# A change to a kernel

A Trainium2 kernel in Tile for eight cores. Each change is traced through the code before it is run; then its result is given, and at the end why.

## The inputs

From the reference program:

~~~python
kernel_name = 'mk_xattn_seq_d2_seqx_r2_433d2f'
~~~

The reference program's inputs, by name, type and shape, before any split over the cores:

~~~text
x: bfloat16 [4, 1024, 512]
ctx_1024: bfloat16 [4, 1024, 512]
L0_xattn_Wq1: bfloat16 [16, 512, 32]
L0_xattn_Wk1: bfloat16 [16, 512, 32]
L0_xattn_Wv1: bfloat16 [16, 512, 32]
L0_xattn_Wq2: bfloat16 [16, 512, 32]
L0_xattn_Wk2: bfloat16 [16, 512, 32]
L0_xattn_Wv2: bfloat16 [16, 512, 32]
L0_xattn_ln1_g: bfloat16 [512]
L0_xattn_ln1_b: bfloat16 [512]
L0_xattn_ln2_g: bfloat16 [512]
L0_xattn_ln2_b: bfloat16 [512]
L0_xattn_ln3_g: bfloat16 [512]
L0_xattn_ln3_b: bfloat16 [512]
L0_xattn_fc1_w: bfloat16 [512, 512]
L0_xattn_fc1_b: bfloat16 [512]
L0_xattn_fc2_w: bfloat16 [512, 512]
L0_xattn_fc2_b: bfloat16 [512]
~~~

## The kernel

This version passes the check below.

~~~python
import numpy as np
import ml_dtypes
import concourse.bass as bass
import concourse.tile as tile
from concourse import mybir
from concourse.masks import make_identity
BF = mybir.dt.bfloat16
F32 = mybir.dt.float32
ALU = mybir.AluOpType
ACTF = mybir.ActivationFunctionType
AX = mybir.AxisListType
H, D, DK, S, B = 16, 512, 32, 1024, 4
EPS = 1e-5
NPT = 18
PVLAG = 8
GROUPS = [list(range(8))]
SCALE = 1.0 / np.sqrt(32.0)
def input_shard_spec():
    four = (("core_a", "core_b"), None, None)
    return {"x": four, "ctx_1024": four}
def _consts():
    p = np.arange(128)
    a = p % 64
    i = np.arange(64)
    diag = np.zeros((2, 128, 64), np.float32)
    tidx = np.zeros((2, 128, 8), np.float32)
    for c in range(2):
        lim = np.where(p < 64, 0, c - 1)
        diag[c] = (a[:, None] <= i[None, :] + lim[:, None])
        off = np.where(p < 64, c, 1 - c)
        tidx[c] = 128 * np.arange(8)[None, :] + 2 * a[:, None] + off[:, None]
    tidx2 = np.zeros((128, 8), np.float32)
    for cp in range(2):
        for m in range(4):
            tidx2[:, cp * 4 + m] = 256 * m + 2 * p + cp
    return diag.astype(ml_dtypes.bfloat16), tidx, tidx2
def kernel(tc, ins, outs):
    nc = tc.nc
    x, ctx = ins["x"], ins["ctx_1024"]
    W = {k: ins["L0_xattn_" + k] for k in (
        "Wq1", "Wk1", "Wv1", "Wq2", "Wk2", "Wv2", "ln1_g", "ln1_b", "ln2_g", "ln2_b",
        "ln3_g", "ln3_b", "fc1_w", "fc1_b", "fc2_w", "fc2_b")}
    out = outs[0]
    pid = nc.partition_id()
    par = nc.snap(pid % 2)
    bat = nc.snap(pid // 2)
    diag_np, tidx_np, tidx2_np = _consts()
    diag_d = nc.inline_tensor(diag_np, name="diagc")
    tidx_d = nc.inline_tensor(tidx_np, name="tidxc")
    tidx2_d = nc.inline_tensor(tidx2_np, name="tidx2c")
    from contextlib import ExitStack
    PE, ACT, DVE, POOL = (mybir.EngineType.PE, mybir.EngineType.Activation,
                          mybir.EngineType.DVE, mybir.EngineType.Pool)
    with ExitStack() as es:
        cp = es.enter_context(tc.tile_pool(name="const", bufs=1))
        big = es.enter_context(tc.tile_pool(name="big", bufs=1))
        stg = es.enter_context(tc.tile_pool(name="stg", bufs=3))
        ptp = es.enter_context(tc.tile_pool(name="pt", bufs=NPT))
        wk = es.enter_context(tc.tile_pool(name="wk", bufs=2))
        sm = es.enter_context(tc.tile_pool(name="sm", bufs=3))
        psp = es.enter_context(tc.tile_pool(name="ps", bufs=1, space=bass.MemoryType.PSUM))
        es.enter_context(tc.manual_schedule(engines={PE, ACT, DVE, POOL}))
        def bank(b, shape, dtype=F32):
            two = int(np.prod(shape[1:])) * (2 if dtype == BF else 4) > 2048
            return psp.tile(shape, dtype, name="bk%d%s" % (b, "w" if two else ""), offset=2048 * b)
        x_sb = big.tile([128, 8, D], BF, name="x_sb", tag="A")
        xv = x[0].rearrange("(j p two) d -> two p j d", p=64, two=2)
        nc.sync.dma_start(out=x_sb[0:64, :, :], in_=xv[bass.ds(par, 1)].squeeze(0))
        nc.scalar.dma_start(out=x_sb[64:128, :, :], in_=xv[bass.ds(1 - par, 1)].squeeze(0))
        def load_w(name, eng, pool, parts=((0, 16),)):
            t = pool.tile([128, H, 4, DK], BF, name="wst" if pool is stg else "w_" + name)
            wv = W[name].rearrange("h (p j) k -> p h (j k)", p=128)
            for a, b in parts:
                eng.dma_start(out=t[:, a:b].rearrange("p h j k -> p h (j k)"), in_=wv[:, a:b])
            return t
        def relayout(dst, src, h0, h1):
            nc.vector.tensor_copy(dst[:, :, 32 * h0:32 * h1].rearrange("p j (h k) -> p h j k", k=32), src[:, h0:h1])
        wk1n = load_w("Wk1", nc.sync, stg, ((0, 4), (4, 16)))
        wq1n = load_w("Wq1", nc.scalar, stg, ((0, 4), (4, 16)))
        wv1 = load_w("Wv1", nc.sync, big)
        x0T = cp.tile([128, 4], BF, name="x0T")
        nc.scalar.dma_start(out=x0T[:], in_=x[0, 0].rearrange("(p j) -> p j", p=128))
        diag = cp.tile([128, 64], BF, name="diag")
        nc.scalar.dma_start(out=diag[:], in_=diag_d[bass.ds(par, 1)].squeeze(0))
        tidx = cp.tile([128, 8], F32, name="tidx")
        nc.scalar.dma_start(out=tidx[:], in_=tidx_d[bass.ds(par, 1)].squeeze(0))
        xo = big.tile([128, 4, D], BF, name="xo")
        xov = x[0].rearrange("(m p two) d -> two p m d", p=128, two=2)
        nc.sync.dma_start(out=xo[:], in_=xov[bass.ds(par, 1)].squeeze(0))
        ctx_sb = big.tile([128, 2, 4, D], BF, name="ctx_sb")
        cv = ctx[0].rearrange("(m p two) d -> two p m d", p=128, two=2)
        for c in range(2):
            nc.sync.dma_start(out=ctx_sb[:, c], in_=cv[c])
        wk2n = load_w("Wk2", nc.sync, stg)
        wv2 = load_w("Wv2", nc.sync, big)
        wq2n = load_w("Wq2", nc.sync, stg)
        fcn = []
        for nme in ("fc1_w", "fc2_w"):
            t = stg.tile([128, 4, D], BF, name="wst")
            nc.sync.dma_start(out=t[:], in_=W[nme].rearrange("(c p) i -> p c i", p=128))
            fcn.append(t)
        tidx2 = cp.tile([128, 8], F32, name="tidx2")
        nc.sync.dma_start(out=tidx2[:], in_=tidx2_d[:, :])
        b1 = cp.tile([128, 4], BF, name="b1")
        nc.sync.dma_start(out=b1[:], in_=W["fc1_b"].rearrange("(c p) -> p c", p=128))
        bc = {}
        for nme in ("ln1_g", "ln1_b", "ln2_g", "ln2_b", "fc2_b", "ln3_g", "ln3_b"):
            t = cp.tile([128, D], BF, name="bc_" + nme)
            nc.sync.dma_start(out=t[:], in_=W[nme][:].partition_broadcast(128))
            bc[nme] = t
        ident = cp.tile([128, 128], BF, name="ident")
        make_identity(nc, ident[:])
        ones = cp.tile([128, 128], BF, name="ones")
        nc.vector.memset(ones[:], 1.0)
        mhalf = cp.tile([128, 1], F32, name="mhalf")
        nc.vector.memset(mhalf[:], -0.5)
        b1f = cp.tile([128, 4], F32, name="b1f")
        def vcopy(o, i):
            nc.vector.tensor_copy(o, i)
        def acopy(o, i):
            nc.scalar.copy(o, i)
        K1T = big.tile([128, 4, S], BF, name="K1T", tag="B")
        Q1T = big.tile([128, 4, 512], BF, name="Q1T")
        V1 = big.tile([128, 8, H, 33], BF, name="V1", tag="C")
        xT = big.tile([128, 4, S], BF, name="xT", tag="E")
        wk1 = big.tile([128, 4, H * DK], BF, name="wk1")
        wq1 = big.tile([128, 4, H * DK], BF, name="wq1")
        wk2 = big.tile([128, 4, H * DK], BF, name="wk2")
        wq2 = big.tile([128, 4, H * DK], BF, name="wq2")
        ctxT = big.tile([128, 4, S], BF, name="ctxT")
        dnx = [0]
        def dn(shape, dtype=F32):
            dnx[0] ^= 1
            return bank(6 + dnx[0], shape, dtype)
        def own_cols(k):
            return xT[:, k, :].rearrange("p (j two i) -> p j two i", two=2, i=64)[:, :, 0, :]
        def projT(dst, w, chunk, rhs_of_k, cpy, b=None):
            ps = dn([128, 512]) if b is None else bank(b, [128, 512])
            for k in range(4):
                nc.tensor.matmul(ps[:], w[:, k, 128 * chunk:128 * chunk + 128], rhs_of_k(k),
                                 start=(k == 0), stop=(k == 3))
            cpy(dst, ps[:])
        def k1_half(chunk, half, cpy=vcopy, b=None):
            projT(K1T[:, chunk, half * 512:(half + 1) * 512], wk1, chunk,
                  lambda k: xT[:, k, half * 512:(half + 1) * 512], cpy, b)
        def q1_all(chunk, cpy=vcopy, b=None):
            projT(Q1T[:, chunk, :], wq1, chunk, own_cols, cpy, b)
        def vproj(dst, w, src, t, cpy=vcopy, b=None):
            ps = dn([128, 512]) if b is None else bank(b, [128, 512])
            for k in range(4):
                nc.tensor.matmul(ps[:], src[:, k, t * 128:(t + 1) * 128], w[:, :, k, :], start=(k == 0), stop=(k == 3))
            cpy(dst[:, t, :, 0:32], ps[:].rearrange("p (h k) -> p h k", h=H))
        def block_q0(q0, name):
            bd = cp.tile([128, 4, 4], BF, name="bd_" + name)
            nc.vector.memset(bd[:], 0.0)
            for j in range(4):
                vcopy(bd[32 * j:32 * j + 32, :, j], q0[32 * j:32 * j + 32, :])
            return bd
        def row0_energy(ps, KT, bd, chs):
            for t in range(8):
                for i, ch in enumerate(chs):
                    nc.tensor.matmul(ps[:, t, 4 * i:4 * i + 4], KT[:, ch, t * 128:(t + 1) * 128],
                                     bd[:, ch, :], start=True, stop=True)
        def row0_count(ps, n, m1):
            nz = sm.tile([128, 8, H], F32, name="nz")[:, :, 0:n]
            nc.vector.tensor_scalar(nz, ps[:], 0.0, None, op0=ALU.not_equal)
            if m1 is not None:
                nc.vector.tensor_tensor(nz, nz, m1.unsqueeze(2).broadcast_to([128, 8, n]), op=ALU.mult)
            cnt = sm.tile([128, H], F32, name="cnt")[:, 0:n]
            nc.vector.tensor_reduce(cnt, nz.rearrange("p t h -> p h t"), axis=AX.X, op=ALU.add)
            cntb = sm.tile([128, H], BF, name="cntb")[:, 0:n]
            vcopy(cntb, cnt)
            return cntb
        def allsum(cntb, n, b=None):
            pl = dn([128, n]) if b is None else bank(b, [128, n])
            nc.tensor.matmul(pl[:], ones[:], cntb, start=True, stop=True)
            return pl
        def len_mask(pl, n, tix):
            ln = sm.tile([128, H], F32, name="ln")[:, 0:n]
            vcopy(ln, pl[:])
            vm = sm.tile([128, 8, H], F32, name="vm")[:, :, 0:n]
            nc.vector.tensor_tensor(vm, tix[:].unsqueeze(2).broadcast_to([128, 8, n]),
                                    ln.unsqueeze(1).broadcast_to([128, 8, n]), op=ALU.is_lt)
            return vm
        def mask_v(V, vm, h0, n):
            nc.gpsimd.tensor_tensor(V[:, :, h0:h0 + n, :], V[:, :, h0:h0 + n, :],
                                    vm.unsqueeze(3).broadcast_to([128, 8, n, 33]), op=ALU.mult)
        nc.gpsimd.memset(V1[:, :, :, 32], 1.0)
        for k in range(4):
            ps = bank((6, 7, 4, 5)[k], [128, S], BF)
            for j in range(8):
                nc.tensor.transpose(ps[:, j * 128:(j + 1) * 128], x_sb[:, j, k::4], ident[:])
            (acopy if k % 2 else vcopy)(xT[:, k, :], ps[:])
        relayout(wk1, wk1n, 0, 4)
        relayout(wq1, wq1n, 0, 4)
        k1_half(0, 0, acopy, 6)
        k1_half(0, 1, acopy, 4)
        q1_all(0, vcopy, 7)
        q0ps = bank(5, [128, 4])
        q0 = cp.tile([128, 4], BF, name="q0")
        bd1 = [None]
        relayout(wk1, wk1n, 4, 16)
        relayout(wq1, wq1n, 4, 16)
        m0 = cp.tile([128, 4], F32, name="m0")
        def do_q0():
            for ch in range(4):
                for k in range(4):
                    nc.tensor.matmul(q0ps[:, ch:ch + 1], wq1[:, k, 128 * ch:128 * ch + 128], x0T[:, k:k + 1],
                                     start=(k == 0), stop=(k == 3))
            vcopy(q0[:], q0ps[:])
            bd1[0] = block_q0(q0, "q1")
        def mask1_chain(ch):
            ps = dn([128, 8, 4])
            row0_energy(ps, K1T, bd1[0], [ch])
            cb = row0_count(ps, 4, None)
            yield
            pl = allsum(cb, 4)
            vm = len_mask(pl, 4, tidx)
            mask_v(V1, vm, 4 * ch, 4)
            yield
        def kq_gen(ch):
            for half in range(2):
                k1_half(ch, half)
                yield
            q1_all(ch)
            yield
            yield from mask1_chain(ch)
        def ctx_gen():
            for k in range(4):
                ps = dn([128, S], BF)
                for j in range(8):
                    nc.tensor.transpose(ps[:, j * 128:(j + 1) * 128], ctx_sb[:, j // 4, j % 4, k::4], ident[:])
                vcopy(ctxT[:, k, :], ps[:])
                if k == 1:
                    relayout(wk2, wk2n, 0, 16)
                yield
        K2T_box = []
        def k2_gen():
            K2T = big.tile([128, 4, S], BF, name="K2T", tag="A")
            K2T_box.append(K2T)
            for ch in range(4):
                for half in range(2):
                    projT(K2T[:, ch, half * 512:(half + 1) * 512], wk2, ch,
                          lambda k: ctxT[:, k, half * 512:(half + 1) * 512], vcopy)
                    yield
        fT = [big.tile([128, 4, D], BF, name="fT%d" % n) for n in range(2)]
        def fc_gen():
            relayout(wq2, wq2n, 0, 16)
            vcopy(b1f[:], b1[:])
            for n in range(2):
                for i in range(4):
                    ps = dn([128, 512], BF)
                    for o in range(4):
                        nc.tensor.transpose(ps[:, o * 128:(o + 1) * 128], fcn[n][:, o, i * 128:(i + 1) * 128], ident[:])
                    vcopy(fT[n][:, i, :], ps[:])
                    if i % 2:
                        yield
        def v1_gen():
            for t in range(8):
                vproj(V1, wv1, xT, t)
                if t == 3:
                    do_q0()
                yield
            yield from mask1_chain(0)
            nc.vector.tensor_reduce(m0[:], xo[:], axis=AX.X, op=ALU.max, apply_absolute_value=True)
            nc.vector.tensor_scalar(m0[:], m0[:], 0.0, None, op0=ALU.is_gt)
        def chain(*gs):
            for g in gs:
                yield from g
        def step(g, n=1):
            for _ in range(n):
                if next(g, "end") == "end":
                    return False
            return True
        z1 = big.tile([128, 4, D], F32, name="z1")
        Dall = big.tile([128, 2, 4, H], F32, name="Dall")
        pend = []
        pvt = {}
        def burst1(ch, j):
            w = 512 - 64 * j
            tiles = [bank(2 * p, [128, 2, 512]) for p in range(2)]
            for r in range(4):
                nc.tensor.matmul(tiles[r // 2][:, r % 2, 0:w], K1T[32 * r:32 * r + 32, ch, j * 128:(j + 1) * 128],
                                 Q1T[32 * r:32 * r + 32, ch, 64 * j:512], start=True, stop=True)
            pts = []
            for p in range(2):
                pt = ptp.tile([128, 2, 512], BF, name="pt")
                nc.scalar.activation(pt[:, :, 64 * j:512], tiles[p][:, :, 0:w], ACTF.Exp, scale=SCALE)
                nc.gpsimd.tensor_tensor(pt[:, :, 64 * j:64 * j + 64], pt[:, :, 64 * j:64 * j + 64],
                                        diag[:].unsqueeze(1).broadcast_to([128, 2, 64]), op=ALU.mult)
                if j % 2:
                    nc.gpsimd.memset(pt[:, :, 64 * j - 64:64 * j], 0.0)
                pts.append(pt)
            pend.append((ch, j, pts))
        def pv1(ch, j, pts):
            for p in range(2):
                if j == 0:
                    pvt[p] = bank(4 + p, [128, 4, 2, 33])
                pv = pvt[p]
                for m in range(j // 2, 4):
                    for h in range(2):
                        nc.tensor.matmul(pv[:, m, h, :], pts[p][:, h, m * 128:(m + 1) * 128],
                                         V1[:, j, 4 * ch + 2 * p + h, :],
                                         start=(j == 0 and m == 0 and h == 0), stop=(j == 7 and h == 1),
                                         skip_group_check=True)
            if j == 7:
                for p in range(2):
                    h0 = 4 * ch + 2 * p
                    pv = pvt[p]
                    vcopy(Dall[:, 0, :, h0:h0 + 2], pv[:, :, :, 32])
                    ri = sm.tile([128, 4, 2], F32, name="ri")
                    nc.vector.reciprocal(ri[:], Dall[:, 0, :, h0:h0 + 2])
                    nc.vector.tensor_tensor(ri[:], ri[:], m0[:].unsqueeze(2).broadcast_to([128, 4, 2]), op=ALU.mult)
                    nc.vector.tensor_tensor(
                        z1[:, :, 32 * h0:32 * h0 + 64].rearrange("p m (h k) -> p m h k", h=2),
                        pv[:, :, :, 0:32], ri[:].unsqueeze(3).broadcast_to([128, 4, 2, 32]), op=ALU.mult)
                c0 = 128 * ch
                eng = nc.vector if ch == 3 else nc.gpsimd
                eng.tensor_tensor(z1[:, :, c0:c0 + 128], z1[:, :, c0:c0 + 128], xo[:, :, c0:c0 + 128], op=ALU.add)
        bg = chain(v1_gen(), kq_gen(1), kq_gen(2), ctx_gen(), kq_gen(3), k2_gen(), fc_gen())
        counts = [3, 3, 3, 3, 2, 2, 2, 2] + [1] * 24
        need = 10 + 5 + 5 + 4 + 5 + 8 + 4 + 1
        done = sum(counts)
        LAG1 = 5
        for sl in range(32):
            burst1(sl // 8, sl % 8)
            n = counts[sl] + (1 if sl >= 8 and (sl - 8) < need - done else 0)
            step(bg, n)
            if len(pend) > LAG1:
                pv1(*pend.pop(0))
        while step(bg):
            pass
        while pend:
            pv1(*pend.pop(0))
        K2T = K2T_box[0]
        def ln_stats(y):
            st = sm.tile([128, 6], F32, name="st")
            nc.vector.bn_stats(st[:], y)
            mv = sm.tile([128, 2], F32, name="mv")
            nc.vector.bn_aggr(mv[:], st[:])
            nc.vector.tensor_scalar(mv[:, 1:2], mv[:, 1:2], EPS, None, op0=ALU.add)
            rs = sm.tile([128, 1], F32, name="rs")
            nc.gpsimd.tensor_tensor(rs[:], mv[:, 1:2], mhalf[:], op=ALU.pow)
            return mv, rs
        def ln_apply(o, y, mv, rs, g, b):
            nc.vector.scalar_tensor_tensor(y, y, mv[:, 0:1], bc[g][:], op0=ALU.subtract, op1=ALU.mult)
            nc.vector.scalar_tensor_tensor(o, y, rs[:], bc[b][:], op0=ALU.mult, op1=ALU.add)
        def transpose4(src_bf, strided, b):
            ps = bank(b, [128, 512], BF)
            for k in range(4):
                s = src_bf[:, k::4] if strided else src_bf[:, k * 128:(k + 1) * 128]
                nc.tensor.transpose(ps[:, k * 128:(k + 1) * 128], s, ident[:])
            return ps
        x1b = big.tile([128, 4, D], BF, name="x1b")
        mine = cp.tile([128, 8], BF, name="mine")
        m1o = cp.tile([128, 4], F32, name="m1o")
        Q2T = big.tile([128, 4, 512], BF, name="Q2T")
        V2 = big.tile([128, 8, H, 33], BF, name="V2", tag="E")
        nc.gpsimd.memset(V2[:, :, :, 32], 1.0)
        absj = wk.tile([128, D], BF, name="absj")
        def ln1(m):
            mv, rs = ln_stats(z1[:, m, :])
            ln_apply(x1b[:, m, :], z1[:, m, :], mv, rs, "ln1_g", "ln1_b")
            nc.scalar.activation(absj[:], x1b[:, m, :], ACTF.Abs, accum_out=m1o[:, m:m + 1])
        def q2_trans(m):
            ps = transpose4(x1b[:, m, :], True, 7)
            xt = wk.tile([128, 4, 128], BF, name="xt")
            acopy(xt[:], ps[:].rearrange("p (k t) -> p k t", k=4))
            return xt
        def q2_proj(m, xt):
            ps = bank(7, [128, 512])
            for ch in range(4):
                for k in range(4):
                    nc.tensor.matmul(ps[:, ch * 128:(ch + 1) * 128], wq2[:, k, 128 * ch:128 * ch + 128], xt[:, k, :],
                                     start=(k == 0), stop=(k == 3))
            acopy(Q2T[:, :, m * 128:(m + 1) * 128], ps[:].rearrange("p (c t) -> p c t", c=4))
        ln1(0)
        vproj(V2, wv2, ctxT, 0, acopy, 6)
        vproj(V2, wv2, ctxT, 1, acopy, 7)
        vproj(V2, wv2, ctxT, 2, acopy, 6)
        xt_ = q2_trans(0)
        ln1(1)
        vproj(V2, wv2, ctxT, 3, acopy, 6)
        q2_proj(0, xt_)
        extra = cp.tile([128, H], F32, name="extra")
        every = cp.tile([128, 8, 8], BF, name="every")
        def bubble_gen():
            ln1(2)
            xt = q2_trans(1)
            yield
            vproj(V2, wv2, ctxT, 4, vcopy, 6)
            q2_proj(1, xt)
            ln1(3)
            yield
            xt = q2_trans(2)
            vproj(V2, wv2, ctxT, 5, vcopy, 6)
            yield
            q2_proj(2, xt)
            nc.vector.tensor_scalar(m1o[:], m1o[:], 0.0, None, op0=ALU.is_gt)
            vcopy(mine[:, 0:4], m1o[:])
            vcopy(mine[:, 4:8], Q2T[:, :, 0])
            with tc.collective(replica_groups=GROUPS, shared_outs=[every[:]], sems=1) as cc:
                (recv,) = cc.sems
                inc = cc.remote_dma_broadcast_einops(every[:], mine[:], remote_sem=recv, repeat="R p f -> S p R f")
                cc.wait_inc(recv, inc, acquire=[every[:]])
            yield
            xt = q2_trans(3)
            vproj(V2, wv2, ctxT, 6, vcopy, 6)
            yield
            q2_proj(3, xt)
            vproj(V2, wv2, ctxT, 7, vcopy, 6)
            yield
            sel = cp.tile([128, 2, 8], BF, name="sel")
            vcopy(sel[:], every[:].rearrange("p (b c) f -> p b c f", c=2)[:, bass.ds(bat, 1)].squeeze(1))
            m1k = cp.tile([128, 8], F32, name="m1k")
            vcopy(m1k[:].rearrange("p (c m) -> p c m", c=2), sel[:, :, 0:4])
            bd2 = block_q0(sel[:, 0, 4:8], "q2")
            yield
            ps = bank(7, [128, 8, H])
            row0_energy(ps, K2T, bd2, range(4))
            cb = row0_count(ps, H, m1k[:])
            pl = allsum(cb, H, 6)
            vm2 = len_mask(pl, H, tidx2)
            kv = sm.tile([128, 8, H], F32, name="kv")
            nc.vector.tensor_tensor(kv[:], vm2, m1k[:].unsqueeze(2).broadcast_to([128, 8, H]), op=ALU.mult)
            for ch in range(4):
                mask_v(V2, kv[:, :, 4 * ch:4 * ch + 4], 4 * ch, 4)
            ex = sm.tile([128, 8, H], F32, name="ex")
            nc.vector.tensor_tensor(ex[:], vm2, kv[:], op=ALU.subtract)
            exc = sm.tile([128, H], F32, name="exc")
            nc.vector.tensor_reduce(exc[:], ex[:].rearrange("p t h -> p h t"), axis=AX.X, op=ALU.add)
            excb = sm.tile([128, H], BF, name="excb")
            vcopy(excb[:], exc[:])
            pse = allsum(excb[:], H, 7)
            vcopy(extra[:], pse[:])
            yield
        scr = [0]
        def next_sc(shape):
            t = bank(2 * (scr[0] % 3), shape)
            scr[0] += 1
            return t
        z2s = {}
        pv2t = [None]
        def burst2(m, ch, half, mid):
            tiles = [next_sc([128, 2, 4, 128]) for _ in range(2)]
            for tt in range(4):
                t = half * 4 + tt
                for r in range(4):
                    nc.tensor.matmul(tiles[r // 2][:, r % 2, tt, :], K2T[32 * r:32 * r + 32, ch, t * 128:(t + 1) * 128],
                                     Q2T[32 * r:32 * r + 32, ch, m * 128:(m + 1) * 128], start=True, stop=True)
            pts = []
            for p in range(2):
                pt = ptp.tile([128, 2, 4, 128], BF, name="pt")
                nc.scalar.activation(pt[:], tiles[p][:], ACTF.Exp, scale=SCALE)
                pts.append(pt)
                if p == 0:
                    for f in mid:
                        f()
            pend.append((m, ch, half, pts))
        def pv2(m, ch, half, pts):
            if ch % 2 == 0 and half == 0:
                pv2t[0] = bank(6, [128, 8, 33])
            pv = pv2t[0]
            for r in range(4):
                for tt in range(4):
                    t = half * 4 + tt
                    hh = 4 * (ch % 2) + r
                    nc.tensor.matmul(pv[:, hh, :], pts[r // 2][:, r % 2, tt, :], V2[:, t, 4 * ch + r, :],
                                     start=(hh == 0 and t == 0), stop=(t == 7), skip_group_check=True)
            if ch % 2 == 1 and half == 1:
                oc = ch // 2
                if oc == 0:
                    z2s[m] = wk.tile([128, D], F32, name="z2")
                z2 = z2s[m]
                po = wk.tile([128, 8, 33], F32, name="po")
                vcopy(po[:], pv[:])
                dsl = Dall[:, 1, m, 8 * oc:8 * oc + 8]
                nc.vector.tensor_tensor(dsl, po[:, :, 32], extra[:, 8 * oc:8 * oc + 8], op=ALU.add)
                ri = sm.tile([128, 8], F32, name="ri2")
                nc.vector.reciprocal(ri[:], dsl)
                nc.vector.tensor_scalar(ri[:], ri[:], m1o[:, m:m + 1], None, op0=ALU.mult)
                zz = z2[:, 256 * oc:256 * oc + 256]
                nc.vector.tensor_tensor(zz.rearrange("p (h k) -> p h k", h=8),
                                        po[:, :, 0:32], ri[:].unsqueeze(2).broadcast_to([128, 8, 32]), op=ALU.mult)
                nc.gpsimd.tensor_tensor(zz, zz, x1b[:, m, 256 * oc:256 * oc + 256], op=ALU.add)
                if oc == 1:
                    chains.append(post(m))
        chains = []
        mids = []
        gas = [big.tile([128, 8, D], BF, name="ga%d" % i, tag="BC"[i % 2]) for i in range(4)]
        def post(m):
            z2 = z2s[m]
            mv, rs = ln_stats(z2[:])
            x2 = wk.tile([128, D], BF, name="x2")
            ln_apply(x2[:], z2[:], mv, rs, "ln2_g", "ln2_b")
            yield
            x2b = wk.tile([128, D], BF, name="x2b")
            nc.gpsimd.tensor_scalar(x2b[:], bc["fc2_b"][:], m0[:, m:m + 1], None, op0=ALU.mult)
            nc.gpsimd.tensor_tensor(x2b[:], x2b[:], x2[:], op=ALU.add)
            yield
            ps = transpose4(x2, False, 7)
            xt = wk.tile([128, 4, 128], BF, name="xt")
            vcopy(xt[:], ps[:].rearrange("p (k t) -> p k t", k=4))
            yield
            ps = bank(7, [128, 512])
            for o in range(4):
                for i in range(4):
                    nc.tensor.matmul(ps[:, o * 128:(o + 1) * 128], fT[0][:, i, o * 128:(o + 1) * 128], xt[:, i, :],
                                     start=(i == 0), stop=(i == 3))
            hT = wk.tile([128, 4, 128], BF, name="hT")
            nc.vector.tensor_tensor(hT[:], ps[:].rearrange("p (o t) -> p o t", o=4),
                                    b1f[:].unsqueeze(2).broadcast_to([128, 4, 128]), op=ALU.add)
            nc.vector.tensor_scalar(hT[:], hT[:], 0.0, None, op0=ALU.max)
            yield
            ps2 = bank(7, [128, 512])
            for o in range(4):
                nc.tensor.matmul(ps2[:], hT[:, o, :], fT[1][:, o, :], start=(o == 0), stop=(o == 3))
            y3 = wk.tile([128, D], F32, name="y3")
            nc.vector.scalar_tensor_tensor(y3[:], ps2[:], m0[:, m:m + 1], x2b[:], op0=ALU.mult, op1=ALU.add)
            mv, rs = ln_stats(y3[:])
            x3 = wk.tile([128, D], BF, name="x3")
            ln_apply(x3[:], y3[:], mv, rs, "ln3_g", "ln3_b")
            yield
            yield
            ps = transpose4(x3, True, 7)
            xt3 = wk.tile([128, 4, 128], BF, name="xt3")
            vcopy(xt3[:], ps[:].rearrange("p (k t) -> p k t", k=4))
            yield
            s1 = next_sc([128, S])
            nm2 = sm.tile([128, 2], F32, name="nm2")
            for half in range(2):
                for k in range(4):
                    nc.tensor.matmul(s1[:, half * 512:(half + 1) * 512], xt3[:, k, :],
                                     ctxT[:, k, half * 512:(half + 1) * 512], start=(k == 0), stop=(k == 3))
            nm = sm.tile([128, 1], F32, name="nm")
            nc.vector.tensor_reduce(nm[:], s1[:], axis=AX.X, op=ALU.max, negate=True)
            pr = wk.tile([128, S], BF, name="pr")
            rsum = sm.tile([128, 1], F32, name="rsum")
            mids.append(lambda: nc.scalar.activation(pr[:], s1[:], ACTF.Exp, bias=nm[:], accum_out=rsum[:]))
            yield
            yield
            pst = bank(7, [128, S], BF)
            for t in range(8):
                nc.tensor.transpose(pst[:, t * 128:(t + 1) * 128], pr[:, t * 128:(t + 1) * 128], ident[:])
            pT = wk.tile([128, S], BF, name="pT")
            vcopy(pT[:], pst[:])
            yield
            ps3 = bank(7, [128, 512])
            for t in range(8):
                nc.tensor.matmul(ps3[:], pT[:, t * 128:(t + 1) * 128], ctx_sb[:, t // 4, t % 4, :],
                                 start=(t == 0), stop=(t == 7))
            rr = sm.tile([128, 1], F32, name="rr")
            nc.vector.reciprocal(rr[:], rsum[:])
            ob = wk.tile([128, D], BF, name="ob")
            nc.vector.scalar_tensor_tensor(ob[:], ps3[:], rr[:], x3[:], op0=ALU.mult, op1=ALU.add)
            ga = gas[m]
            with tc.collective(replica_groups=GROUPS, shared_outs=[ga[:]], sems=1) as cc:
                (recv,) = cc.sems
                inc = cc.remote_dma_broadcast_einops(ga[:], ob[:], remote_sem=recv, repeat="R p f -> S p R f")
                cc.wait_inc(recv, inc, acquire=[ga[:]])
            nc.sync.dma_start(out=out.rearrange("b (m p c) d -> m p b c d", p=128, c=2)[m],
                              in_=ga[:].rearrange("p (b c) d -> p b c d", c=2))
            yield
        bg = bubble_gen()
        for sl in range(32):
            mid, mids = mids, []
            burst2(sl // 8, (sl % 8) // 2, sl % 2, mid)
            if sl < 9:
                step(bg)
            lag = PVLAG if sl < 10 else max(1, PVLAG - (sl - 9))
            while len(pend) > lag:
                pv2(*pend.pop(0))
            chains = [c for c in chains if step(c)]
        while pend:
            pv2(*pend.pop(0))
        while chains:
            for f in mids:
                f()
            mids = []
            chains = [c for c in chains if step(c)]
~~~

## The check

Each version is built for the chip and then run in the instruction-level simulator with its race detector on. The run must end, and the outputs must be finite and agree with the reference within bounds. A version can fail by a data race, a semaphore race, a deadlock, NaN or inf, wrong values, a read of memory that it has not written, or a refusal by the build. The simulator fills memory that was never written with NaN and refuses most reads of bytes that still belong to an earlier tile. Tile gives a tile its slot at its first write; tiles of one tag take their slots in the order in which the code first writes them, while other ready work may be reordered; a deadlock over slots is found when the kernel is built. The race detector takes semaphore waits and drains, with what follows from them, as order. Queue order serves between TensorE's matmuls and transposes, except in the row-tile case below; on another engine it does not order a compute instruction's write after an earlier compute instruction's read, whatever the distance. It also counts as data races, when nothing orders them, two engines on one PSUM bank and 32-partition quadrant, reads included; two matmuls from different row tiles of one tiling mode into one bank and quadrant; and two Pool instructions in which different Q7 cores both read or both write the same 16 partitions, the cores being counted from each operand's start partition. A wait on an engine's compute instruction covers its earlier compute instructions. Most reads of SBUF or PSUM bytes last written under another tensor's name are refused, padding included.

## Change 1, to the kernel above

~~~diff
--- before.py
+++ after.py
@@ -15,6 +15,7 @@
 PVLAG = 8
 GROUPS = [list(range(8))]
 SCALE = 1.0 / np.sqrt(32.0)
+SAFE_LO, SAFE_HI = 1e-25, 1e30
 def input_shard_spec():
     four = (("core_a", "core_b"), None, None)
     return {"x": four, "ctx_1024": four}
@@ -33,7 +34,13 @@
     for cp in range(2):
         for m in range(4):
             tidx2[:, cp * 4 + m] = 256 * m + 2 * p + cp
-    return diag.astype(ml_dtypes.bfloat16), tidx, tidx2
+    tkey = np.zeros((3, S), np.float32)
+    tq = np.zeros((2, 128, 4), np.float32)
+    for c in range(2):
+        tkey[c] = tidx[c].T.reshape(-1)
+        tq[c] = 256 * np.arange(4)[None, :] + 2 * p[:, None] + c
+    tkey[2] = tidx2.T.reshape(-1)
+    return diag.astype(ml_dtypes.bfloat16), tidx, tidx2, tkey, tq
 def kernel(tc, ins, outs):
     nc = tc.nc
     x, ctx = ins["x"], ins["ctx_1024"]
@@ -44,10 +51,12 @@
     pid = nc.partition_id()
     par = nc.snap(pid % 2)
     bat = nc.snap(pid // 2)
-    diag_np, tidx_np, tidx2_np = _consts()
+    diag_np, tidx_np, tidx2_np, tkey_np, tq_np = _consts()
     diag_d = nc.inline_tensor(diag_np, name="diagc")
     tidx_d = nc.inline_tensor(tidx_np, name="tidxc")
     tidx2_d = nc.inline_tensor(tidx2_np, name="tidx2c")
+    tkey_d = nc.inline_tensor(tkey_np, name="tkeyc")
+    tq_d = nc.inline_tensor(tq_np, name="tqc")
     from contextlib import ExitStack
     PE, ACT, DVE, POOL = (mybir.EngineType.PE, mybir.EngineType.Activation,
                           mybir.EngineType.DVE, mybir.EngineType.Pool)
@@ -119,12 +128,13 @@
             nc.vector.tensor_copy(o, i)
         def acopy(o, i):
             nc.scalar.copy(o, i)
-        K1T = big.tile([128, 4, S], BF, name="K1T", tag="B")
+        K1T = big.tile([128, 4, S], BF, name="K1T")
         Q1T = big.tile([128, 4, 512], BF, name="Q1T")
-        V1 = big.tile([128, 8, H, 33], BF, name="V1", tag="C")
+        V1 = big.tile([128, 8, H, 33], BF, name="V1")
         xT = big.tile([128, 4, S], BF, name="xT", tag="E")
-        wk1 = big.tile([128, 4, H * DK], BF, name="wk1")
-        wq1 = big.tile([128, 4, H * DK], BF, name="wq1")
+        wkq1 = big.tile([128, 2, 4, H * DK], BF, name="wkq1", tag="B")
+        wk1, wq1 = wkq1[:, 0], wkq1[:, 1]
+        lens = cp.tile([128, 2, H], F32, name="lens")
         wk2 = big.tile([128, 4, H * DK], BF, name="wk2")
         wq2 = big.tile([128, 4, H * DK], BF, name="wq2")
         ctxT = big.tile([128, 4, S], BF, name="ctxT")
@@ -175,8 +185,7 @@
             pl = dn([128, n]) if b is None else bank(b, [128, n])
             nc.tensor.matmul(pl[:], ones[:], cntb, start=True, stop=True)
             return pl
-        def len_mask(pl, n, tix):
-            ln = sm.tile([128, H], F32, name="ln")[:, 0:n]
+        def len_mask(pl, n, tix, ln):
             vcopy(ln, pl[:])
             vm = sm.tile([128, 8, H], F32, name="vm")[:, :, 0:n]
             nc.vector.tensor_tensor(vm, tix[:].unsqueeze(2).broadcast_to([128, 8, n]),
@@ -215,7 +224,7 @@
             cb = row0_count(ps, 4, None)
             yield
             pl = allsum(cb, 4)
-            vm = len_mask(pl, 4, tidx)
+            vm = len_mask(pl, 4, tidx, lens[:, 0, 4 * ch:4 * ch + 4])
             mask_v(V1, vm, 4 * ch, 4)
             yield
         def kq_gen(ch):
@@ -272,7 +281,7 @@
                 if next(g, "end") == "end":
                     return False
             return True
-        z1 = big.tile([128, 4, D], F32, name="z1")
+        z1 = big.tile([128, 4, D], F32, name="z1", tag="C")
         Dall = big.tile([128, 2, 4, H], F32, name="Dall")
         pend = []
         pvt = {}
@@ -358,7 +367,7 @@
         V2 = big.tile([128, 8, H, 33], BF, name="V2", tag="E")
         nc.gpsimd.memset(V2[:, :, :, 32], 1.0)
         absj = wk.tile([128, D], BF, name="absj")
-        def ln1(m):
+        def ln1(m, z1=z1):
             mv, rs = ln_stats(z1[:, m, :])
             ln_apply(x1b[:, m, :], z1[:, m, :], mv, rs, "ln1_g", "ln1_b")
             nc.scalar.activation(absj[:], x1b[:, m, :], ACTF.Abs, accum_out=m1o[:, m:m + 1])
@@ -384,18 +393,8 @@
         q2_proj(0, xt_)
         extra = cp.tile([128, H], F32, name="extra")
         every = cp.tile([128, 8, 8], BF, name="every")
-        def bubble_gen():
-            ln1(2)
-            xt = q2_trans(1)
-            yield
-            vproj(V2, wv2, ctxT, 4, vcopy, 6)
-            q2_proj(1, xt)
-            ln1(3)
-            yield
-            xt = q2_trans(2)
-            vproj(V2, wv2, ctxT, 5, vcopy, 6)
-            yield
-            q2_proj(2, xt)
+        m1k = cp.tile([128, 8], F32, name="m1k")
+        def share_row0():
             nc.vector.tensor_scalar(m1o[:], m1o[:], 0.0, None, op0=ALU.is_gt)
             vcopy(mine[:, 0:4], m1o[:])
             vcopy(mine[:, 4:8], Q2T[:, :, 0])
@@ -403,16 +402,9 @@
                 (recv,) = cc.sems
                 inc = cc.remote_dma_broadcast_einops(every[:], mine[:], remote_sem=recv, repeat="R p f -> S p R f")
                 cc.wait_inc(recv, inc, acquire=[every[:]])
-            yield
-            xt = q2_trans(3)
-            vproj(V2, wv2, ctxT, 6, vcopy, 6)
-            yield
-            q2_proj(3, xt)
-            vproj(V2, wv2, ctxT, 7, vcopy, 6)
-            yield
+        def cross_mask_gen():
             sel = cp.tile([128, 2, 8], BF, name="sel")
             vcopy(sel[:], every[:].rearrange("p (b c) f -> p b c f", c=2)[:, bass.ds(bat, 1)].squeeze(1))
-            m1k = cp.tile([128, 8], F32, name="m1k")
             vcopy(m1k[:].rearrange("p (c m) -> p c m", c=2), sel[:, :, 0:4])
             bd2 = block_q0(sel[:, 0, 4:8], "q2")
             yield
@@ -420,7 +412,7 @@
             row0_energy(ps, K2T, bd2, range(4))
             cb = row0_count(ps, H, m1k[:])
             pl = allsum(cb, H, 6)
-            vm2 = len_mask(pl, H, tidx2)
+            vm2 = len_mask(pl, H, tidx2, lens[:, 1, :])
             kv = sm.tile([128, 8, H], F32, name="kv")
             nc.vector.tensor_tensor(kv[:], vm2, m1k[:].unsqueeze(2).broadcast_to([128, 8, H]), op=ALU.mult)
             for ch in range(4):
@@ -434,6 +426,30 @@
             pse = allsum(excb[:], H, 7)
             vcopy(extra[:], pse[:])
             yield
+        def cross_mask():
+            for _ in cross_mask_gen():
+                pass
+        def bubble_gen():
+            ln1(2)
+            xt = q2_trans(1)
+            yield
+            vproj(V2, wv2, ctxT, 4, vcopy, 6)
+            q2_proj(1, xt)
+            ln1(3)
+            yield
+            xt = q2_trans(2)
+            vproj(V2, wv2, ctxT, 5, vcopy, 6)
+            yield
+            q2_proj(2, xt)
+            share_row0()
+            yield
+            xt = q2_trans(3)
+            vproj(V2, wv2, ctxT, 6, vcopy, 6)
+            yield
+            q2_proj(3, xt)
+            vproj(V2, wv2, ctxT, 7, vcopy, 6)
+            yield
+            yield from cross_mask_gen()
         scr = [0]
         def next_sc(shape):
             t = bank(2 * (scr[0] % 3), shape)
@@ -485,9 +501,11 @@
                 nc.gpsimd.tensor_tensor(zz, zz, x1b[:, m, 256 * oc:256 * oc + 256], op=ALU.add)
                 if oc == 1:
                     chains.append(post(m))
+                    if m == 3:
+                        chains.append(flag_gen())
         chains = []
         mids = []
-        gas = [big.tile([128, 8, D], BF, name="ga%d" % i, tag="BC"[i % 2]) for i in range(4)]
+        ga_tags = ["B", "C", "B", "C"]
         def post(m):
             z2 = z2s[m]
             mv, rs = ln_stats(z2[:])
@@ -553,13 +571,37 @@
             nc.vector.reciprocal(rr[:], rsum[:])
             ob = wk.tile([128, D], BF, name="ob")
             nc.vector.scalar_tensor_tensor(ob[:], ps3[:], rr[:], x3[:], op0=ALU.mult, op1=ALU.add)
-            ga = gas[m]
+            ga = big.tile([128, 8, D], BF, name="ga", tag=ga_tags[m])
             with tc.collective(replica_groups=GROUPS, shared_outs=[ga[:]], sems=1) as cc:
                 (recv,) = cc.sems
                 inc = cc.remote_dma_broadcast_einops(ga[:], ob[:], remote_sem=recv, repeat="R p f -> S p R f")
                 cc.wait_inc(recv, inc, acquire=[ga[:]])
             nc.sync.dma_start(out=out.rearrange("b (m p c) d -> m p b c d", p=128, c=2)[m],
                               in_=ga[:].rearrange("p (b c) d -> p b c d", c=2))
+            yield
+        flagi = cp.tile([128, 1], mybir.dt.int32, name="flagi")
+        def flag_gen():
+            lo = sm.tile([128, 128], F32, name="lo")
+            dfl = Dall[:].rearrange("p a m h -> p (a m h)")
+            nc.vector.tensor_scalar(lo[:], dfl, SAFE_LO, None, op0=ALU.is_ge)
+            nc.vector.scalar_tensor_tensor(lo[:], dfl, SAFE_HI, lo[:], op0=ALU.is_le, op1=ALU.mult)
+            okm = sm.tile([128, 1], F32, name="okm")
+            nc.vector.tensor_reduce(okm[:], lo[:], axis=AX.X, op=ALU.min)
+            bad = cp.tile([128, 2], BF, name="bad")
+            nc.vector.tensor_scalar(bad[:], okm[:].broadcast_to([128, 2]), 0.5, None, op0=ALU.is_lt)
+            yield
+            bads = cp.tile([128, 8, 2], BF, name="bads")
+            with tc.collective(replica_groups=GROUPS, shared_outs=[bads[:]], sems=1) as cc:
+                (recv,) = cc.sems
+                inc = cc.remote_dma_broadcast_einops(bads[:], bad[:], remote_sem=recv, repeat="R p f -> S p R f")
+                cc.wait_inc(recv, inc, acquire=[bads[:]])
+            yield
+            yield
+            fps = bank(6, [128, 16])
+            nc.tensor.matmul(fps[:], ones[:], bads[:].rearrange("p r f -> p (r f)"), start=True, stop=True)
+            fm = sm.tile([128, 1], F32, name="fm")
+            nc.vector.tensor_reduce(fm[:], fps[:], axis=AX.X, op=ALU.max)
+            vcopy(flagi[:], fm[:])
             yield
         bg = bubble_gen()
         for sl in range(32):
@@ -578,3 +620,78 @@
                 f()
             mids = []
             chains = [c for c in chains if step(c)]
+        def attn_max(e, pen, m, h, KT, QT, V, tkey, lim, mrow, z, mk):
+            ch, r = h // 4, h % 4
+            ps = bank(0, [128, S])
+            for half in range(2):
+                nc.tensor.matmul(ps[:, half * 512:(half + 1) * 512],
+                                 QT[32 * r:32 * r + 32, ch, m * 128:(m + 1) * 128],
+                                 KT[32 * r:32 * r + 32, ch, half * 512:(half + 1) * 512], start=True, stop=True)
+            nc.vector.tensor_scalar(pen[:], tkey[:], lim, -3e38, op0=ALU.is_gt, op1=ALU.mult)
+            if mrow is None:
+                nc.vector.tensor_tensor(e[:], ps[:], pen[:], op=ALU.add)
+            else:
+                nc.vector.tensor_tensor(e[:], ps[:], mrow[:], op=ALU.mult)
+                nc.vector.tensor_tensor(e[:], e[:], pen[:], op=ALU.add)
+            nm = sm.tile([128, 1], F32, name="nm")
+            nc.vector.tensor_reduce(nm[:], e[:], axis=AX.X, op=ALU.max, negate=True)
+            nc.vector.tensor_scalar(nm[:], nm[:], float(SCALE), None, op0=ALU.mult)
+            P = ptp.tile([128, S], BF, name="pt")
+            den = sm.tile([128, 1], F32, name="rsum")
+            nc.scalar.activation(P[:], e[:], ACTF.Exp, bias=nm[:], scale=SCALE, accum_out=den[:])
+            pst = bank(7, [128, S], BF)
+            for t in range(8):
+                nc.tensor.transpose(pst[:, t * 128:(t + 1) * 128], P[:, t * 128:(t + 1) * 128], ident[:])
+            PT = ptp.tile([128, S], BF, name="pt")
+            vcopy(PT[:], pst[:])
+            po = bank(6, [128, 33])
+            for t in range(8):
+                nc.tensor.matmul(po[:], PT[:, t * 128:(t + 1) * 128], V[:, t, h, :], start=(t == 0), stop=(t == 7))
+            nc.vector.reciprocal(den[:], den[:])
+            nc.vector.tensor_scalar(z[:, 32 * h:32 * h + 32], po[:, 0:32], den[:], mk[:, m:m + 1],
+                                    op0=ALU.mult, op1=ALU.mult)
+        flag = nc.values_load(flagi[0:1, 0:1], min_val=0, max_val=128)
+        with tc.If(flag > 0):
+            lenm = sm.tile([128, 2, H], F32, name="lenm")
+            tq = sm.tile([128, 4], F32, name="tq")
+            nc.sync.dma_start(out=tq[:], in_=tq_d[bass.ds(par, 1)].squeeze(0))
+            tkey = stg.tile([128, S], F32, name="wst")
+            pen = stg.tile([128, S], F32, name="wst")
+            mrow = stg.tile([128, S], F32, name="wst")
+            e = big.tile([128, S], F32, name="e_max", tag="B")
+            nc.sync.dma_start(out=tkey[:], in_=tkey_d[bass.ds(par, 1), :].squeeze(0).partition_broadcast(128))
+            nc.vector.tensor_scalar(lenm[:, 0, :], lens[:, 0, :], -1.0, None, op0=ALU.add)
+            z1 = big.tile([128, 4, D], F32, name="z1", tag="C")
+            ga_tags[:] = "CCCC"
+            for m in range(4):
+                for h in range(H):
+                    lim = sm.tile([128, 1], F32, name="nm1")
+                    nc.vector.tensor_tensor(lim[:], tq[:, m:m + 1], lenm[:, 0, h:h + 1], op=ALU.min)
+                    attn_max(e, pen, m, h, K1T, Q1T, V1, tkey, lim[:], None, z1[:, m, :], m0)
+                nc.vector.tensor_tensor(z1[:, m, :], z1[:, m, :], xo[:, m, :], op=ALU.add)
+            for m in range(4):
+                ln1(m, z1)
+                q2_proj(m, q2_trans(m))
+            share_row0()
+            cross_mask()
+            ps = bank(0, [128, S])
+            for t in range(8):
+                dg = wk.tile([128, 128], BF, name="dg")
+                nc.vector.tensor_scalar(dg[:], ident[:], m1k[:, t:t + 1], None, op0=ALU.mult)
+                nc.tensor.matmul(ps[:, t * 128:(t + 1) * 128], ones[:], dg[:], start=True, stop=True)
+            vcopy(mrow[:], ps[:])
+            for t in range(8):
+                vproj(V2, wv2, ctxT, t, vcopy, 4)
+            nc.vector.tensor_tensor(V2[:, :, :, 0:32], V2[:, :, :, 0:32],
+                                    m1k[:].unsqueeze(2).unsqueeze(3).broadcast_to([128, 8, H, 32]), op=ALU.mult)
+            nc.sync.dma_start(out=tkey[:], in_=tkey_d[2, :].partition_broadcast(128))
+            nc.vector.tensor_scalar(lenm[:, 1, :], lens[:, 1, :], -1.0, None, op0=ALU.add)
+            for m in range(4):
+                z2s[m] = wk.tile([128, D], F32, name="z2")
+                for h in range(H):
+                    attn_max(e, pen, m, h, K2T, Q2T, V2, tkey, lenm[:, 1, h:h + 1], mrow, z2s[m], m1o)
+                nc.vector.tensor_tensor(z2s[m][:], z2s[m][:], x1b[:, m, :], op=ALU.add)
+                g = post(m)
+                while step(g):
+                    while mids:
+                        mids.pop(0)()
~~~

### Trace

1. The diff in order, without judgement.
- Constants `SAFE_LO`, `SAFE_HI`; `tkey` (3 x 1024) and `tq` (2 x 128 x 4) become inline DRAM tensors.
- `K1T` and `V1` lose tags B and C. `wk1`, `wq1` become halves of `wkq1`, tag B. `lens` is new.
- `len_mask` writes its length into a `lens` slice.
- `z1` takes tag C; `ln1` takes `z1` as a default argument.
- The bubble is split into `share_row0`, `cross_mask_gen`, `bubble_gen`; `m1k` moves outward.
- `ga` is made inside `post`, tag from `ga_tags`.
- `flag_gen` is appended to `chains` at m == 3: bank 6, tiles `lo`, `okm`, `bad`, `bads`, `fm`, `flagi`, one collective.
- After the main loop come `values_load` and `tc.If(flag > 0)`, holding a max-subtracted attention on banks 0/1, 6, 7 and tags wst, B, C, pt.

2. Space, in bytes per partition. Const: seventeen 32-byte tiles 544, plus diag 128, seven bc 7168, ident and ones 512, lens 128, extra 64, every 128, giving 8672. Big: A, B, C, K1T, ctx_sb, ctxT and the two fT make 57344; V1 and E make 16896; eight tiles of 4096 make 32768; Dall 512; total 107520. stg 3 x 4096 = 12288; pt 18 x 2048 = 36864. wk is 2 x 17696 = 35392 with `dg`. sm is 3 x 3296 = 9888 (five tiles of 512, 128 for cnt and exc, 128 lenm, fifteen of 32). The sum is 210624. The Trainium skill's SBUF page leaves about 208 KiB after the descriptor scratch. It fits, with about 2,200 bytes left.

3. Tag B. `wkq1[:, 0]` is a view [128, 4, 512], so `w[:, k, 128 * chunk:...]` and the rearrange in `relayout` keep their shapes. The relayouts of heads 0..4 and 4..16 write every column. Can ga0 land on weights still needed? The last readers are `k1_half(3, 1)` and `q1_all(3)`, both in the first background chain, drained by `while step(bg)`. The slot of 8192 bytes fits both, and the release depends on the readers.

4. Tag C. `z1` is 4 x 512 x 4 = 8192 bytes; ga1 is 8 x 512 x 2 = 8192. The last reader of `z1` is `ln1(3)` in the second bubble step, long before `post(1)`. Remote cores write ga1, so can another core write before this core is done with `z1`? The write goes through `tc.collective(..., shared_outs=[ga[:]])`, the route by which ga tiles already reused a slot, and the new tile takes its slot only after release of `z1`. The first writes run z1, ga1, ga3, which is code order.

5. `V1` and `K1T` now keep their own bytes, as the fallback needs. `V1[:, :, :, 32]` is memset, columns 0..31 are written by `vproj`, and nothing overwrites them later.

6. `lens`. For ch 0, columns 0..4 of row 0 are written, then 4..8, 8..12, 12..16; row 1 is written whole by `cross_mask_gen`. `len_mask` reads the same slice with `ln.unsqueeze(1).broadcast_to([128, 8, n])`: n = 4 and n = 16 agree with `vm`. Both DVE instructions touch a tracked tile, so the read waits on the write.

7. Bubble split. The sequence of yields is: ln1(2) and xt; proj 1; xt 2; proj 2 and share; xt 3; proj 3; sel and bd2; mask. That is eight steps, as before; `if sl < 9` covers them. `m1k` is written before `row0_count` reads it.

8. `flag_gen`. Is all of `Dall` written? Row 0 gets `Dall[:, 0, :, h0:h0 + 2]` for eight head pairs; row 1 gets eight heads per (m, oc). The generator is appended after the oc == 1 write of m = 3, the last one. The flattening 2 x 4 x 16 = 128 matches `lo`. `okm` is broadcast to two columns, so `bad` is fully written. All is DVE on SBUF.

9. Its bank. `bank(6, [128, 16])` shares bank 6 with `pv2t[0]`. At sl = 31 the lag is 1, so the last `pv2` runs in `while pend`, and its bank-6 read `vcopy(po[:], pv[:])` precedes the append. The fps matmul runs on a later step and the tile waits for that release. Post(3) uses bank 7 and next_sc pairs 0/1, 2/3, 4/5, so it does not collide.

10. Collectives. `bads` is [128, 8, 2], source [128, 2], the einops pattern used for `every`. All cores trace the same order. Each collective has its own `sems=1`, and `acquire` orders the matmul after arrival.

11. Branch agreement. `fps` sums `bads` over partitions for all eight cores, so the maximum is the same everywhere, between 0 and 128, matching `max_val=128`. `vcopy(flagi[:], fm[:])` precedes the load. Could one core enter the collectives inside the branch alone? No, the flag is common.

12. Is the branch taken? It needs a denominator below 1e-25 or above 1e30. The main path uses exp without a maximum and gives finite right outputs; ordinary scores put sums near the number of keys. The printed lines do not show the draw, so the branch is traced too.

13. Branch legality. `ps` is 4096 bytes, each half one bank, N = 512, both operands at partition 32r. Heads h and h + 1 are different row tiles writing bank 0: unordered? DVE reads `ps` into `e` between them, and the next matmul must wait for that read, which waited for the earlier matmul. This closes it; the skill's PSUM page counts only simultaneous access. `pen` uses one fp32 pointer scalar and one immediate; the z write uses two fp32 pointers, as the skill's VectorE page requires of pairs. The V2 multiply has three free dimensions, like the z1 product in `pv1`.

14. Branch slots. wst holds tkey, pen, mrow in three slots of 4096. Tag B: e after ga2, alive to the end; hence `ga_tags[:] = "CCCC"`, otherwise ga0 would wait on `e` while m = 1..3 still need it. Tag C: z1 ends with ln1(3), then four ga in turn, each output DMA freeing the slot. z2 has two slots and m runs one after another. `mids` is emptied after each step, so `pr` is written before its transposes.

15. Branch values. Key order: `tkey[c]` is tidx transposed and flattened, t * 128 + p, the column order of xT; row 2 matches ctxT. `lim = min(tq, len - 1)` is the causal and length limit. V2 is rebuilt by eight `vproj` and scaled by `m1k`; `mrow` zeroes masked keys' scores while they stay in the denominator.

16. Weighing. No fault is found. The riskiest new access is the remote write of ga1 onto `z1`'s slot, closed by `ga = big.tile(..., tag=ga_tags[m])` under `shared_outs`. The remaining risk is whether the builder accepts a branch holding collectives under the manual schedule, which the printed lines do not show. The forecast is a pass.

Verdict before the run: it passes the check (chance of passing: 73 in 100).

### Result

The version passed the check.

## Why change 1 passed

A near version deadlocked:

~~~text
concourse.bass_interp.DeadlockException: Deadlock detected!
Tile ga2_1515 (needed by I-3350, InstRemoteDMABroadcastHostgenTriggerAnt from kernel.py::575) is waiting for a slot of tag 'B' of pool 'big' (bufs=1); all of that tag's slots are held by ga0_1513.
If the tiles on a line above must be live at the same time, raise bufs= for their tag or give some of them another tag.
Core 0, ins I-3351, InstRegisterAlu from kernel.py::575 deadlocked waiting for instruction I-3350, InstRemoteDMABroadcastHostgenTriggerAnt from kernel.py::575 to start in instruction I-3351
[cut]
~~~

From that version to this one:

~~~diff
--- before.py
+++ after.py
@@ -506,5 +506,5 @@
         chains = []
         mids = []
-        gas = [big.tile([128, 8, D], BF, name="ga%d" % i, tag="BC"[i % 2]) for i in range(4)]
+        ga_tags = ["B", "C", "B", "C"]
         def post(m):
             z2 = z2s[m]
@@ -572,5 +572,5 @@
             ob = wk.tile([128, D], BF, name="ob")
             nc.vector.scalar_tensor_tensor(ob[:], ps3[:], rr[:], x3[:], op0=ALU.mult, op1=ALU.add)
-            ga = gas[m]
+            ga = big.tile([128, 8, D], BF, name="ga", tag=ga_tags[m])
             with tc.collective(replica_groups=GROUPS, shared_outs=[ga[:]], sems=1) as cc:
                 (recv,) = cc.sems
@@ -663,4 +663,5 @@
             nc.vector.tensor_scalar(lenm[:, 0, :], lens[:, 0, :], -1.0, None, op0=ALU.add)
             z1 = big.tile([128, 4, D], F32, name="z1", tag="C")
+            ga_tags[:] = "CCCC"
             for m in range(4):
                 for h in range(H):
~~~

The place most likely to break is slot reuse when `post` runs a second time inside `tc.If(flag > 0)`. Tags B and C have `bufs=1`. The near version made all four `ga` tiles once, in `gas`, with tags alternating between B and C, and `post(m)` took `gas[m]` in both passes.

On the main path the tiles are written in the order ga0, ga1, ga2, ga3. The fallback then writes ga0 again, so ga0's last accessor comes after ga2's first write. The message shows this: ga2 waits for tag B, "held by ga0", at the `tc.collective` line in `post`. ga0 cannot be released until the branch has used it, and the branch comes after ga2.

The passing version writes `ga = big.tile([128, 8, D], BF, name="ga", tag=ga_tags[m])` inside `post`. Each call makes a new tile, whose last use is its own output DMA, so the slot is freed before the next tile of that tag.

Inside the branch, `e` holds tag B through all four m, so `ga_tags[:] = "CCCC"` puts the fallback's `ga` on C, after `z1`'s last read in `ln1(3, z1)`. Without that line, ga0 on B would wait on `e`, which later m still write; that variant was not run.

The message names only the holder, ga0; that a slot is held until its tile's last accessor is how Tile releases a tile.

On a chip. No chip run of this version is shown, and a pass in the simulator leaves that open.

The trace in hindsight. The forecast was right. Steps 14 and 4 reached the deciding points: tag B is held by `e` in the branch, and the tile made inside `post` takes C's slot after `z1`. Neither said that one `gas` list reused in both passes would deadlock. Step 2's total recounts to 210624.

Step 16's last risk, whether the builder "accepts a branch holding collectives under the manual schedule", is settled by the pass: it builds. Step 12 left open whether the branch is taken. The pass does not settle that, so the branch's values in step 15 rest on reading alone.

Step 5 is false where it says of `V1`'s columns that "nothing overwrites them later": `mask_v(V1, vm, 4 * ch, 4)` multiplies them in place, column 32 included, so the branch reads a masked `V1`. The keys that it zeroes are those at or past the length, which `lim` excludes as well, so the forecast does not turn on it.

To carry over. When a block that writes a `bufs=1` tile is traced a second time, in a fallback branch, and another tile of that tag is first written between the two, check that each call makes its own tile, and that no tile alive across the branch holds the tag it asks for.
